# A change to a kernel

A Trainium2 kernel in Tile for eight cores. Each change is traced through the code before it is run; then its result is given, and at the end why.

## The inputs

From the reference program:

~~~python
kernel_name = 'mk_sandwich_d1_jaxref_r8_66b27e'
_drawn_inputs = setup_float32
def setup_float32(seed: int=0):
    np.random.seed(seed)
    _w = jnp.asarray
    def _L0_attn_setup():
        import jax, jax.numpy as jnp
        import numpy as np
        H = 16
        HD = 64
        W = 128
        G = 32
        EPS = 1e-06
        NEG = -1e+30
        key = jax.random.key(0)
        ks = jax.random.split(key, 7)
        B, S, D = (1, 1024, 128)
        inner = H * HD
        s = 0.02
        return {'x': jax.random.normal(ks[0], (B, S, D), jnp.float32), 'norm_w': jnp.ones((D,), jnp.float32), 'w_q': jax.random.normal(ks[1], (D, inner), jnp.float32) * s, 'w_k': jax.random.normal(ks[2], (D, inner), jnp.float32) * s, 'w_v': jax.random.normal(ks[3], (D, inner), jnp.float32) * s, 'w_out': jax.random.normal(ks[4], (inner, D), jnp.float32) * s, 'scorer_w': jax.random.normal(ks[5], (D, 1), jnp.float32) * s, 'scorer_b': jnp.zeros((1,), jnp.float32)}
    _L0_attn_in = _L0_attn_setup()
    def _L0_ffn_setup():
        import jax, jax.numpy as jnp
        import numpy as np
        NUM_EXPERTS = 8
        CAPACITY = 80
        key = jax.random.key(0)
        ks = jax.random.split(key, 5)
        D, E, F = (128, NUM_EXPERTS, 512)
        inputs = jax.random.normal(ks[0], (2, 256, D), dtype=jnp.float32)
        gate_w = jax.random.normal(ks[1], (D, E), dtype=jnp.float32) * 0.02
        gate_b = jnp.zeros((E,), dtype=jnp.float32)
        w1 = jax.random.normal(ks[2], (E, D, F), dtype=jnp.float32) * 0.02
        b1 = jnp.zeros((E, F), dtype=jnp.float32)
        w2 = jax.random.normal(ks[3], (E, F, D), dtype=jnp.float32) * 0.02
        b2 = jnp.zeros((E, D), dtype=jnp.float32)
        return {'inputs': inputs, 'gate_w': gate_w, 'gate_b': gate_b, 'w1': w1, 'b1': b1, 'w2': w2, 'b2': b2}
    _L0_ffn_in = _L0_ffn_setup()
    _d = {'L0_attn_x': _L0_attn_in['x'], 'L0_attn_norm_w': _L0_attn_in['norm_w'], 'L0_attn_w_q': _L0_attn_in['w_q'], 'L0_attn_w_k': _L0_attn_in['w_k'], 'L0_attn_w_v': _L0_attn_in['w_v'], 'L0_attn_w_out': _L0_attn_in['w_out'], 'L0_attn_scorer_w': _L0_attn_in['scorer_w'], 'L0_attn_scorer_b': _L0_attn_in['scorer_b'], 'L0_ffn_gate_w': _L0_ffn_in['gate_w'], 'L0_ffn_gate_b': _L0_ffn_in['gate_b'], 'L0_ffn_w1': _L0_ffn_in['w1'], 'L0_ffn_b1': _L0_ffn_in['b1'], 'L0_ffn_w2': _L0_ffn_in['w2'], 'L0_ffn_b2': _L0_ffn_in['b2']}
    _x0 = _d['L0_attn_x']
    _d['L0_attn_x'] = jax.random.normal(jax.random.fold_in(jax.random.key(0), 1), (1, 2048, 128), dtype=_x0.dtype)
    del _x0
    return _d
def setup_float32(seed=0):
    import zlib
    import numpy as np
    out = dict(_drawn_inputs(seed))
    spreads = {'L0_attn_norm_w': (1.0, 0.2),
     'L0_ffn_gate_b': (0.0, 0.1),
     'L0_ffn_b1': (0.0, 0.1),
     'L0_ffn_b2': (0.0, 0.1)}
    factors = {'L0_attn_w_q': 3.087, 'L0_attn_w_k': 3.775}
    for name, (base, spread) in spreads.items():
        noise = np.random.default_rng([zlib.crc32(name.encode()), seed]).standard_normal(out[name].shape)
        drawn = base * np.exp(spread * noise) if base else spread * noise
        out[name] = jnp.asarray(drawn.astype(out[name].dtype))
    for name, factor in factors.items():
        out[name] = (out[name] * factor).astype(out[name].dtype)
    return out
def setup_inputs():
    return {k: jnp.asarray(v).astype(jnp.bfloat16) for k, v in setup_float32(0).items()}
~~~

## The kernel

This version passes the check below.

~~~python
import concourse.bass as bass
from concourse import mybir
F32 = mybir.dt.float32
F16 = mybir.dt.float16
BF = mybir.dt.bfloat16
I32 = mybir.dt.int32
ALU = mybir.AluOpType
ACTF = mybir.ActivationFunctionType
AX = mybir.AxisListType
GROUPS = [list(range(8))]
NEG = -1.0e30
TINY = 1.1754943508222875e-38
def input_shard_spec():
    return {"L0_attn_x": (None, ("core_a", "core_b", "hbm"), None)}
def kernel(tc, ins, outs):
    nc = tc.nc
    v, s, g, pe, sp = nc.vector, nc.scalar, nc.gpsimd, nc.tensor, nc.sync
    x = ins["L0_attn_x"][0]
    out = outs[0]
    with tc.sbuf_pool(name="sb", bufs=1) as sb, \
         tc.psum_pool(name="pa", bufs=3) as pa, \
         tc.psum_pool(name="pb", bufs=2) as pb, \
         tc.manual_schedule(engines={mybir.EngineType.PE, mybir.EngineType.Activation, mybir.EngineType.DVE}):
        def T(shape, dt, name):
            return sb.tile(shape, dt, name=name)
        def PA(shape, dt=F32):
            return pa.tile(shape, dt, name="A", tag="A")
        def PB(shape, dt=F32):
            return pb.tile(shape, dt, name="B", tag="B")
        def mm(o_, l_, r_, start, stop=True):
            return pe.matmul(o_, lhsT=l_, rhs=r_, start=start, stop=stop, skip_group_check=True)
        xp = T([128, 2, 128], BF, "xp")
        sp.dma_start(out=xp[:], in_=x.rearrange("(p t) d -> p t d", t=2))
        nwc = T([128, 1], BF, "nwc")
        nwr = T([128, 128], BF, "nwr")
        swr = T([128, 128], BF, "swr")
        s.dma_start(out=nwr[:], in_=ins["L0_attn_norm_w"][:].unsqueeze(0).to_broadcast([128, 128]))
        sp.dma_start(out=swr[:], in_=ins["L0_attn_scorer_w"][:, :].rearrange("d o -> o d").to_broadcast([128, 128]))
        s.dma_start(out=nwc[:], in_=ins["L0_attn_norm_w"][:].unsqueeze(1))
        s.preload_act_table_set("natural_log_exp_and_others")
        gw = T([128, 8], BF, "gw")
        sp.dma_start(out=gw[:], in_=ins["L0_ffn_gate_w"][:, :])
        wk = T([128, 1024], BF, "wk")
        wq = T([128, 1024], BF, "wq")
        wv = T([128, 1024], BF, "wv")
        sp.dma_start(out=wk[:], in_=ins["L0_attn_w_k"][:, :])
        s.dma_start(out=wq[:], in_=ins["L0_attn_w_q"][:, :])
        sp.dma_start(out=wv[:], in_=ins["L0_attn_w_v"][:, :])
        gbr = T([128, 8], BF, "gbr")
        wob = T([128, 8, 128], BF, "wob")
        sp.dma_start(out=wob[:], in_=ins["L0_attn_w_out"][:, :].rearrange("(c p) d -> p c d", p=128))
        sp.dma_start(out=gbr[:], in_=ins["L0_ffn_gate_b"][:].unsqueeze(0).to_broadcast([128, 8]))
        b1 = T([128, 512], BF, "b1")
        b2 = T([80, 8, 128], BF, "b2")
        w1 = T([128, 8, 512], BF, "w1")
        w2 = T([128, 8, 4, 128], BF, "w2")
        eps5 = T([128, 1], F32, "eps5")
        g.memset(eps5[:], 1e-5)
        eps11 = T([128, 1], F32, "eps11")
        g.memset(eps11[:], 1e-11)
        warm_r = T([128, 512], F16, "warm_r")
        v.memset(warm_r[:], 0.0)
        one32 = T([128, 128], F32, "one32")
        v.memset(one32[:], 1.0)
        negt = T([128, 256], F32, "negt")
        v.memset(negt[:], -TINY)
        oneh = T([128, 128], F16, "oneh")
        v.memset(oneh[:], 1.0)
        oneb = T([128, 128], BF, "oneb")
        g.memset(oneb[:], 1.0)
        cand = T([16, 2, 66], F32, "cand")
        v.memset(cand[:], 0.0)
        kgbd = T([128, 8, 64], F16, "kgbd")
        v.memset(kgbd[:], 0.0)
        vg = T([128, 4, 65], F16, "vg")
        id32 = T([128, 128], F32, "id32")
        g.affine_select(out=id32[:], in_=one32[:], compare_op=ALU.is_equal, fill=0.0, base=0,
                        pattern=[[1, 128]], channel_multiplier=-1)
        idb = T([128, 128], BF, "idb")
        g.tensor_copy(out=idb[:], in_=id32[:])
        idh = T([128, 128], F16, "idh")
        g.tensor_copy(out=idh[:], in_=id32[:])
        tie = T([128, 2, 256], F32, "tie")
        for t in range(2):
            g.affine_select(out=tie[:, t], in_=negt[:], compare_op=ALU.is_gt, fill=0.0, base=t,
                            pattern=[[-1, 2], [-2, 128]], channel_multiplier=2)
        bias2 = T([128, 1], F32, "bias2")
        g.memset(bias2[:], 2.0)
        def iota32(shape, pattern, base, cm, name, dt=F32):
            t = T(shape, I32, name + "_i")
            g.iota(t[:], pattern=pattern, base=base, channel_multiplier=cm)
            f = T(shape, dt, name)
            g.tensor_copy(out=f[:], in_=t[:])
            return f
        z16 = T([128, 2, 129], F16, "z16")
        li_ = T([128, 2], I32, "li_")
        g.iota(li_[:], pattern=[[1, 2]], base=0, channel_multiplier=2)
        g.tensor_copy(out=z16[:, :, 128], in_=li_[:])
        slot4 = iota32([128, 4, 32], [[0, 4], [1, 32]], 0, 0, "slot4")
        pid_i = T([1, 1], I32, "pid_i")
        wp = PA([128, 512])
        for _ in range(8):
            mm(wp[:], warm_r[:, 0:128], warm_r[:], True)
        def rsqrt(dst, src, scale, bias, name):
            ln = T([128, 2], F32, name)
            s.activation(out=ln[:], in_=src, func=ACTF.Ln, scale=scale, bias=bias)
            s.activation(out=dst, in_=ln[:], func=ACTF.Exp, scale=-0.5)
            return ln
        def stats(src, name):
            st = T([128, 2, 6], F32, name + "_st")
            mv = T([128, 2, 2], F32, name + "_mv")
            for t in range(2):
                v.bn_stats(out=st[:, t], in_=src[:, t])
            for t in range(2):
                v.bn_aggr(out=mv[:, t], in_=st[:, t])
            return mv
        xTp = PA([128, 256], BF)
        for t in range(2):
            pe.transpose(xTp[:, t * 128:(t + 1) * 128], in_=xp[:, t], identity=idb[:])
        mvx = stats(xp, "xp")
        rz = T([128, 2], F32, "rz")
        rsqrt(rz[:], mvx[:, :, 1], 1.0 + 1e-6, eps11[:, 0:1], "lnz")
        rx = T([128, 2], F32, "rx")
        rsqrt(rx[:], mvx[:, :, 1], 1.0, eps5[:, 0:1], "lnrx")
        ws = T([128, 128], F32, "ws")
        v.tensor_tensor(out=ws[:], in0=nwr[:], in1=swr[:], op=ALU.mult)
        nmr = T([128, 2], F32, "nmr")
        jk = [T([128, 256], F32, "jk0"), T([128, 256], F32, "jk1")]
        dot = T([128, 2], F32, "dot")
        for t in range(2):
            v.scalar_tensor_tensor(out=jk[t][:, 0:128], in0=xp[:, t], scalar=mvx[:, t, 0:1], in1=ws[:], op0=ALU.subtract,
                                   op1=ALU.mult, accum_out=dot[:, t:t + 1])
            if t == 0:
                v.scalar_tensor_tensor(out=nmr[:], in0=mvx[:, :, 0], scalar=-1.0, in1=rz[:], op0=ALU.mult, op1=ALU.mult)
        sc = T([128, 2], F32, "sc")
        v.tensor_tensor(out=sc[:], in0=dot[:], in1=rz[:], op=ALU.mult)
        for t in range(2):
            s.activation(out=z16[:, t, 0:128], in_=xp[:, t], func=ACTF.Identity, scale=rz[:, t:t + 1], bias=nmr[:, t:t + 1])
        nw32 = T([128, 1], F32, "nw32")
        v.tensor_copy(out=nw32[:], in_=nwc[:])
        rp1 = PB([128, 256])
        for t in range(2):
            pe.transpose(rp1[:, t * 128:(t + 1) * 128], in_=sc[:, t:t + 1].to_broadcast([128, 128]), identity=id32[:])
        hTp = PB([128, 256], F16)
        for t in range(2):
            pe.transpose(hTp[:, t * 128:(t + 1) * 128], in_=z16[:, t, 0:128], identity=idh[:])
        hT = T([128, 256], F16, "hT")
        gw32 = T([128, 8], F32, "gw32")
        g.tensor_copy(out=gw32[:], in_=gw[:])
        s.activation(out=hT[:].rearrange("d (p t) -> d t p", t=2), in_=hTp[:].rearrange("d (t p) -> d t p", t=2),
                     func=ACTF.Copy, scale=nw32[:, 0:1])
        xT = T([128, 256], BF, "xT")
        s.copy(out=xT[:], in_=xTp[:])
        def ranks(rp, col, name):
            rk = T([128, 2], F32, name)
            for b in range(2):
                rk_i = v.scalar_tensor_tensor(out=jk[b][:].rearrange("p (t q) -> p t q", t=2), in0=rp, scalar=col(b),
                                              in1=tie[:, b].rearrange("p (t q) -> p t q", t=2), op0=ALU.subtract,
                                              op1=ALU.is_gt, accum_out=rk[:, b:b + 1])
            ranks.last = rk_i
            return rk
        pid = g.partition_id()
        g.store(pid_i[0:1, 0:1], pid)
        for _ in range(2):
            mm(wp[:], warm_r[:, 0:128], warm_r[:], True)
        rk1 = ranks(rp1[:].rearrange("p (t q) -> p t q", t=2), lambda b: sc[:, b:b + 1], "rk1")
        oh1 = T([128, 2, 32], F16, "oh1")
        v.tensor_tensor(out=oh1[:], in0=slot4[:, 0].unsqueeze(1).to_broadcast([128, 2, 32]), in1=rk1[:].unsqueeze(2).to_broadcast([128, 2, 32]), op=ALU.is_equal)
        oh1s = T([128, 2, 32], F32, "oh1s")
        v.tensor_tensor(out=oh1s[:], in0=slot4[:, 0].unsqueeze(1).to_broadcast([128, 2, 32]), in1=rk1[:].unsqueeze(2).to_broadcast([128, 2, 32]), op=ALU.is_equal)
        kT = T([128, 8, 256], F16, "kT")
        qT = T([128, 8, 256], F16, "qT")
        va = T([128, 2, 16, 65], F16, "va")
        g.memset(va[:, :, :, 64:65], 1.0)
        zero32 = T([128, 128], F32, "zero32")
        g.memset(zero32[:], 0.0)
        cmask = T([128, 128], BF, "cmask")
        g.affine_select(out=cmask[:], in_=zero32[:], compare_op=ALU.is_ge, fill=NEG,
                        base=0, pattern=[[1, 128]], channel_multiplier=-1)
        cm4 = cmask[:].unsqueeze(1).to_broadcast([128, 4, 128])
        PT = T([128, 2, 2, 2, 512], F16, "PT")
        def project(wt, dst, c4, *evac):
            p = PA([128, 4, 256])
            for c in range(4):
                cc_ = c4 * 4 + c
                mm(p[:, c], wt[:, cc_ * 128:(cc_ + 1) * 128], hT[:], c % 2 == 0)
            n_ = 4 // len(evac)
            es_ = [f(out=dst[:, c4 * 4 + n_ * i:c4 * 4 + n_ * i + n_], in_=p[:, n_ * i:n_ * i + n_]) for i, f in enumerate(evac)]
            if len(es_) == 2:
                tc.declare_no_dep(es_[1].ins, es_[0].ins, reason="separate banks")
        sps = {}
        def score_mm(hf, w):
            p = PA([128, 2, 512])
            sps[hf, w] = p
            for par in range(2):
                mm(p[:, par].rearrange("p (c q) -> p c q", c=4), idb[:], cm4, True, False)
            for c in range(4):
                cc_ = hf * 4 + c
                for par in range(2):
                    sl = slice(64 * par, 64 * par + 64)
                    mm(p[:, par, c * 128:(c + 1) * 128], kT[sl, cc_, w * 128:(w + 1) * 128],
                       qT[sl, cc_, w * 128:(w + 1) * 128], False)
        def score_exp(hf, w):
            s.activation(out=PT[:, w, hf], in_=sps[hf, w][:], func=ACTF.Exp, scale=0.125, bias=bias2[:, 0:1])
        vps = {}
        def value_mm(w):
            p = PA([128, 1024])
            vps[w] = p
            for c in range(2):
                mm(p[:, c * 512:(c + 1) * 512], hT[:, w * 128:(w + 1) * 128], wv[:, c * 512:(c + 1) * 512], True)
        def value_evac(w, c0, c1, evac):
            evac(out=va[:, w, c0:c1, 0:64], in_=vps[w][:].rearrange("p (h d) -> p h d", h=16)[:, c0:c1])
        project(wk, kT, 0, s.copy)
        project(wq, qT, 0, v.tensor_copy, s.copy)
        cpt = PB([128, 512])
        cp = cpt[0:16, 0:260].rearrange("p (b f) -> p b f", b=2)
        n = 0
        for b in range(2):
            for t in range(2):
                mm(cp[:, b, 0:129], oh1[:, t].rearrange("p (s b) -> p b s", b=2)[:, b], z16[:, t], n == 0, t == 1)
                n += 1
        for b in range(2):
            for t in range(2):
                mm(cp[:, b, 129:130], oh1s[:, t].rearrange("p (s b) -> p b s", b=2)[:, b], sc[:, t:t + 1], False, t == 1)
        for t in range(2):
            mm(cpt[:, 320:352], sc[:, t:t + 1].to_broadcast([128, 128]), oh1s[:, t], False, t == 1)
        gpp = PB([128, 3, 8])
        mm(gpp[:, 2], oneb[:], gw[:], True)
        for t in range(2):
            mm(gpp[:, t], xT[:, t * 128:(t + 1) * 128], gw[:], False)
        v.tensor_copy(out=cand[:].bitcast(F16)[:, :, 0:129], in_=cp[:, :, 0:129])
        v.tensor_copy(out=cand[:, :, 65:66], in_=cp[:, :, 129:130])
        candr = T([128, 32], F32, "candr")
        v.tensor_copy(out=candr[:], in_=cpt[:, 320:352])
        evs = T([128, 2, 66], F32, "evs")
        evr = T([128, 8, 32], F32, "evr")
        with tc.collective(replica_groups=GROUPS, shared_outs=[evs[:], evr[:]], sems=1) as cc:
            (recv,) = cc.sems
            inc = cc.remote_dma_broadcast_einops(evs[:].rearrange("p a b -> p (a b)"), cand[:].rearrange("p a b -> p (a b)"),
                                                 remote_sem=recv, repeat="R p f -> S (R p) f")
            inc += cc.remote_dma_broadcast_einops(evr[:], candr[:], remote_sem=recv, repeat="R p f -> S p R f")
            trig = [i for i in nc.cur_bb.bb.instructions if i.engine == mybir.EngineType.Pool][-1]
            cc.wait_inc(recv, inc, acquire=[evs[:], evr[:]])
        sg = T([128, 8], F32, "sg")
        v.tensor_copy(out=sg[:], in_=gpp[:, 2])
        nX8 = T([128, 2, 8], F32, "nX8")
        for t in range(2):
            v.scalar_tensor_tensor(out=nX8[:, t], in0=sg[:], scalar=mvx[:, t, 0:1], in1=gpp[:, t], op0=ALU.mult, op1=ALU.subtract)
        pid_f = T([1, 1], F32, "pid_f")
        v.tensor_copy(out=pid_f[:], in_=pid_i[:])
        project(wk, kT, 1, v.tensor_copy)
        project(wq, qT, 1, s.copy)
        score_mm(0, 0)
        score_exp(0, 0)
        pidp = PB([128, 1])
        mm(pidp[:], one32[0:1, :], pid_f[:], True)
        own = T([128, 1], F32, "own")
        v.tensor_copy(out=own[:], in_=pidp[:])
        with tc.issue_after(trig):
            pc_i = T([128, 1], I32, "pc_i")
            g.iota(pc_i[:], pattern=[[0, 1]], base=0, channel_multiplier=1)
            sb_i = T([128, 1], I32, "sb_i")
            v.tensor_scalar(out=sb_i[:], in0=pc_i[:], scalar1=4, scalar2=8, op0=ALU.arith_shift_right, op1=ALU.arith_shift_left)
            sb_f = T([128, 1], F32, "sb_f")
            v.tensor_copy(out=sb_f[:], in_=sb_i[:])
            rel = T([128, 1], F32, "rel")
            v.scalar_tensor_tensor(out=rel[:], in0=own[:], scalar=-256.0, in1=sb_f[:], op0=ALU.mult, op1=ALU.add)
            posq = iota32([128, 256], [[1, 256]], 0, 0, "posq")
            g.memset(vg[:, :, 64:65], 1.0)
            ev = evs[:].bitcast(F16)
            rows = evr[:].rearrange("p r (q b) -> p b (r q)", b=2)
            rk2 = ranks(rows, lambda b: evs[:, b, 65:66], "rk2")
            rank2_i = ranks.last
            score_mm(0, 1)
            score_exp(0, 1)
            value_mm(0)
            oh2 = T([128, 2, 4, 32], F16, "oh2")
            v.tensor_tensor(out=oh2[:].rearrange("p b j k -> p b (j k)"),
                            in0=slot4[:].rearrange("p j k -> p (j k)").unsqueeze(1).to_broadcast([128, 2, 128]),
                            in1=rk2[:].unsqueeze(2).to_broadcast([128, 2, 128]), op=ALU.is_equal)
            gi = T([128, 2], F16, "gi")
            v.tensor_scalar(out=gi[:], in0=ev[:, :, 128], scalar1=rel[:, 0:1], scalar2=None, op0=ALU.add)
            score_mm(1, 0)
            score_exp(1, 0)
            hgp = PB([128, 33])
            for b in range(2):
                mm(hgp[:, 0:32], ev[:, b, 0:128], oh2[:, b, 0], b == 0, b == 1)
            for b in range(2):
                mm(hgp[:, 32:33], oh2[:, b].rearrange("p j k -> p (j k)"), gi[:, b:b + 1], False, b == 1)
            value_evac(0, 0, 4, v.tensor_copy)
            score_mm(1, 1)
            score_exp(1, 1)
            hg = T([128, 32], F16, "hg")
            v.tensor_scalar(out=hg[:], in0=hgp[:, 0:32], scalar1=nw32[:, 0:1], scalar2=None, op0=ALU.mult)
            gic = T([128, 1], F32, "gic")
            v.tensor_copy(out=gic[:], in_=hgp[:, 32:33])
            gmask = T([128, 256], BF, "gmask")
            v.tensor_scalar(out=gmask[:], in0=posq[:], scalar1=gic[:, 0:1], scalar2=NEG, op0=ALU.is_lt, op1=ALU.mult)
            value_evac(0, 4, 8, v.tensor_copy)
            kgp = PB([128, 8, 32])
            for c in range(8):
                mm(kgp[:, c], wk[:, c * 128:(c + 1) * 128], hg[:], c == 0)
            vgp = PB([128, 4, 64])
            wv4 = wv[:].rearrange("p (a g b d) -> p a b g d", a=2, g=4, b=2)
            for j in range(4):
                mm(vgp[32 * j:32 * j + 32], hg[:], wv4[:, j // 2, j % 2], True)
            v.tensor_copy(out=kgbd[0:64, :, 0:32], in_=kgp[0:64])
            v.tensor_copy(out=kgbd[64:128, :, 32:64], in_=kgp[64:128])
            PG = T([128, 4, 256], F16, "PG")
            gm2 = gmask[:].unsqueeze(1).to_broadcast([128, 2, 256])
            pgp = PA([128, 4, 256])
            for hf in range(2):
                mm(pgp[:, 2 * hf:2 * hf + 2], idb[:], gm2, True, False)
            for gg in range(4):
                for k in range(2):
                    mm(pgp[64 * k:64 * k + 64, gg], kgbd[:, gg + 4 * k], qT[:, gg + 4 * k], False)
            for w in range(2):
                sl = slice(w * 128, w * 128 + 128)
                s.activation(out=PG[:, :, sl], in_=pgp[:, :, sl], func=ACTF.Exp, scale=0.125, bias=bias2[:, 0:1])
            v.tensor_copy(out=vg[:, :, 0:64], in_=vgp[:])
            value_evac(0, 8, 16, v.tensor_copy)
            value_mm(1)
            value_evac(1, 0, 16, s.copy)
            o16 = T([128, 2, 1024], F16, "o16")
            rl = T([128, 2, 4, 4], F32, "rl")
            oT = T([128, 8, 256], F16, "oT")
            pvt = {}
            pva = {}
            def pv_local(hf, w):
                if (hf, w) == (1, 0):
                    pvt[hf, w] = [PB([128, 260]), PB([128, 260])]
                else:
                    p = pva[hf, w] = PA([128, 2, 512])
                    pvt[hf, w] = [p[:, 0], p[:, 1]]
                for k in range(2):
                    for gg in range(4):
                        mm(pvt[hf, w][k][:, gg * 65:gg * 65 + 65], PT[:, w, hf, k, gg * 128:gg * 128 + 128], va[:, w, 8 * hf + 2 * gg + k], gg == 0, False)
            def pv_global(hf, w):
                for gg in range(4):
                    for k in range(2):
                        j = 2 * hf + k
                        sl = slice(32 * j, 32 * j + 32)
                        mm(pvt[hf, w][k][:, gg * 65:gg * 65 + 65], PG[sl, gg, w * 128:(w + 1) * 128], vg[sl, gg], False)
            def parts(hf, w):
                o_ = o16[:, w, hf * 512:(hf + 1) * 512].rearrange("p (g k d) -> p k g d", g=4, k=2)
                r_ = rl[:, w, hf * 2:hf * 2 + 2]
                if (hf, w) == (1, 0):
                    for k in range(2):
                        yield pvt[hf, w][k][:].rearrange("p (g d) -> p g d", g=4), r_[:, k], o_[:, k]
                else:
                    pv = pva[hf, w][:, :, 0:260].rearrange("p k (g d) -> p k g d", g=4)
                    yield pv, r_, o_
            def recip(hf, w):
                for pv, r_, o_ in parts(hf, w):
                    v.reciprocal(out=r_, in_=pv[..., 64])
            def normalise(hf, w):
                for pv, r_, o_ in parts(hf, w):
                    v.tensor_tensor(out=o_, in0=pv[..., 0:64], in1=r_.unsqueeze(len(r_.shape)).to_broadcast(list(o_.shape)), op=ALU.mult)
            def flip(hf, w, evac):
                if len(evac) == 2:
                    tp = PA([128, 2, 1024], F16)[:, :, 0:256].rearrange("p a (c q) -> p a c q", c=2)
                    for c in range(4):
                        cc_ = hf * 4 + c
                        pe.transpose(tp[:, c // 2, c % 2], in_=o16[:, w, cc_ * 128:(cc_ + 1) * 128], identity=idh[:])
                    es_ = [f(out=oT[:, hf * 4 + 2 * i:hf * 4 + 2 * i + 2, w * 128:(w + 1) * 128], in_=tp[:, i]) for i, f in enumerate(evac)]
                    tc.declare_no_dep(es_[1].ins, es_[0].ins, reason="separate banks")
                    return
                tp = (PA if (hf, w) == (0, 0) else PB)([128, 4, 128], F16)
                for c in range(4):
                    cc_ = hf * 4 + c
                    pe.transpose(tp[:, c], in_=o16[:, w, cc_ * 128:(cc_ + 1) * 128], identity=idh[:])
                evac[0](out=oT[:, hf * 4:hf * 4 + 4, w * 128:(w + 1) * 128], in_=tp[:])
            xc = T([128, 2, 128], F32, "xc")
            for t in range(2):
                g.tensor_scalar(out=xc[:, t], in0=xp[:, t], scalar1=mvx[:, t, 0:1], scalar2=None, op0=ALU.subtract)
            lnx = T([128, 2, 128], F32, "lnx")
            for t in range(2):
                g.tensor_scalar(out=lnx[:, t], in0=xc[:, t], scalar1=rx[:, t:t + 1], scalar2=None, op0=ALU.mult)
            vxe = T([128, 2], F32, "vxe")
            v.tensor_scalar(out=vxe[:], in0=mvx[:, :, 1], scalar1=1.0 + 1e-5, scalar2=None, op0=ALU.add)
            pv_local(0, 0)
            pv_local(1, 0)
            pv_global(0, 0)
            pv_global(1, 0)
            recip(0, 0)
            recip(1, 0)
            normalise(0, 0)
            normalise(1, 0)
            oT2 = oT[:].rearrange("p c (q t) -> p c t q", t=2)
            def project_out(hf):
                for t in range(2):
                    for c in range(4 * hf, 4 * hf + 4):
                        mm(a[:, t], oT2[:, c, t], wob[:, c], False, c == 7)
            pv_local(0, 1)
            pv_global(0, 1)
            recip(0, 1)
            normalise(0, 1)
            flip(0, 0, [s.copy])
            pv_local(1, 1)
            pv_global(1, 1)
            recip(1, 1)
            normalise(1, 1)
            flip(1, 0, [s.copy])
            a_ = PA([128, 2, 512])
            a = a_[:, :, 0:128]
            for t in range(2):
                mm(a[:, t], id32[:], lnx[:, t], True, False)
            flip(0, 1, [s.copy])
            flip(1, 1, [s.copy, v.tensor_copy])
            project_out(0)
            project_out(1)
            ew = T([128, 8], F32, "ew")
            for e in range(8):
                g.memset(ew[:, e:e + 1], 2.0 ** -e)
            triI = T([128, 128], F16, "triI")
            g.affine_select(out=triI[:], in_=oneh[:], compare_op=ALU.is_ge, fill=0.0,
                            base=0, pattern=[[1, 128]], channel_multiplier=-1)
            triS = T([128, 128], F16, "triS")
            g.affine_select(out=triS[:], in_=oneh[:], compare_op=ALU.is_gt, fill=0.0,
                            base=0, pattern=[[1, 128]], channel_multiplier=-1)
            eoff = T([128, 2, 8], F16, "eoff")
            eo_i = T([128, 2, 8], I32, "eo_i")
            g.iota(eo_i[:], pattern=[[0, 2], [256, 8]], base=-1, channel_multiplier=0)
            eo_f = T([128, 2, 8], F32, "eo_f")
            g.tensor_copy(out=eo_f[:], in_=eo_i[:])
            g.tensor_scalar(out=eoff[:], in0=eo_f[:], scalar1=1.0 / 128.0, scalar2=None, op0=ALU.mult)
            cslot = iota32([128, 8, 80], [[256, 8], [1, 80]], 0, 0, "cslot", F16)
            prow = iota32([128, 8], [[256, 8]], 0, 1, "prow")
            e256 = iota32([128, 8], [[256, 8]], 0, 0, "e256")
            rid = iota32([128, 8, 8], [[1, 8], [0, 8]], 0, 0, "rid")
            rlow = T([128, 8, 8], F32, "rlow")
            g.tensor_scalar(out=rlow[:], in0=rid[:], scalar1=own[:, 0:1], scalar2=None, op0=ALU.is_lt)
            g.memset(b1[:], 0.0)
            sp.dma_start(out=b2[:], in_=ins["L0_ffn_b2"][:, :].unsqueeze(0).to_broadcast([80, 8, 128]))
            sp.dma_start(out=b1[0:8], in_=ins["L0_ffn_b1"][:, :])
            after = mybir.DependencyInfo(mybir.DependencyClass.Sync, mybir.DependencyReason.DATA)
            for h in range(4):
                ld = sp.dma_start(out=w1[:, 2 * h:2 * h + 2], in_=ins["L0_ffn_w1"][2 * h:2 * h + 2].rearrange("e d f -> d e f"))
                tc.add_manual_dep(ld.ins, rank2_i.ins.name, after, reason="leave the queues to the exchange")
            for h in range(4):
                ld = sp.dma_start(out=w2[:, 2 * h:2 * h + 2], in_=ins["L0_ffn_w2"][2 * h:2 * h + 2].rearrange("e (p c) d -> p e c d", c=4))
                tc.add_manual_dep(ld.ins, rank2_i.ins.name, after, reason="leave the queues to the exchange")
            selx = T([128, 640], F16, "selx")
            sely = T([128, 640], F16, "sely")
            g.memset(selx[:], 1.0)
            g.affine_select(out=sely[:], in_=selx[:], compare_op=ALU.is_ge, fill=0.0, base=0,
                            pattern=[[1, 640]], channel_multiplier=-80)
            g.affine_select(out=selx[:], in_=sely[:], compare_op=ALU.is_ge, fill=0.0, base=79,
                            pattern=[[-1, 640]], channel_multiplier=80)
        as_ = T([128, 2, 128], F32, "as_")
        sta = T([128, 2, 6], F32, "sta")
        mva = T([128, 2, 2], F32, "mva")
        c1_ = s.copy(out=as_[:, 1], in_=a[:, 1])
        b0_ = v.bn_stats(out=sta[:, 0], in_=a[:, 0])
        c0_ = s.copy(out=as_[:, 0], in_=a[:, 0])
        b1_ = v.bn_stats(out=sta[:, 1], in_=a[:, 1])
        tc.declare_no_dep(b0_.ins, c1_.ins, reason="separate banks")
        tc.declare_no_dep(b1_.ins, c0_.ins, reason="separate banks")
        for t in range(2):
            v.bn_aggr(out=mva[:, t], in_=sta[:, t])
        wp = PB([128, 512])
        for k in range(1):
            mm(wp[:], warm_r[:, 0:128], warm_r[:], True)
        aTp = PB([128, 256])
        for t in (1, 0):
            pe.transpose(aTp[:, t * 128:(t + 1) * 128], in_=as_[:, t], identity=id32[:])
        aT = T([128, 256], F32, "aT")
        s.copy(out=aT[:], in_=aTp[:])
        ra = T([128, 2], F32, "ra")
        lna = rsqrt(ra[:], mva[:, :, 1], 1.0, eps5[:, 0:1], "lna")
        ra2 = T([128, 2], F32, "ra2")
        s.activation(out=ra2[:], in_=lna[:], func=ACTF.Exp, scale=-1.0)
        gap = PB([128, 2, 8])
        for t in range(2):
            mm(gap[:, t], aT[:, t * 128:(t + 1) * 128], gw32[:], t == 0)
        c2 = T([128, 2], F32, "c2")
        for t in range(2):
            v.scalar_tensor_tensor(out=jk[t][:, 0:128], in0=a[:, t], scalar=2.0 / 128.0, in1=xc[:, t], op0=ALU.mult, op1=ALU.mult,
                                   accum_out=c2[:, t:t + 1])
        v1 = T([128, 2], F32, "v1")
        v2 = T([128, 2], F32, "v2")
        v.scalar_tensor_tensor(out=v2[:], in0=ra2[:], scalar=-1e-5, in1=vxe[:], op0=ALU.mult, op1=ALU.add)
        v.tensor_tensor(out=v1[:], in0=c2[:], in1=ra[:], op=ALU.mult)
        v.tensor_tensor(out=v1[:], in0=v1[:], in1=v2[:], op=ALU.add)
        r1 = T([128, 2], F32, "r1")
        rsqrt(r1[:], v1[:], 1.0, 0.0, "lnr")
        s.preload_act_table_set("gelu_apprx_tanh_and_others")
        ng = T([128, 2, 8], F32, "ng")
        nL = T([128, 2, 8], F32, "nL")
        for t in range(2):
            v.scalar_tensor_tensor(out=ng[:, t], in0=sg[:], scalar=mva[:, t, 0:1], in1=gap[:, t], op0=ALU.mult, op1=ALU.subtract)
        for t in range(2):
            v.scalar_tensor_tensor(out=nL[:, t], in0=ng[:, t], scalar=ra[:, t:t + 1], in1=nX8[:, t], op0=ALU.mult, op1=ALU.add)
        u = T([128, 2, 128], F32, "u")
        nb = T([128, 2], F32, "nb")
        nbr = T([128, 2], F32, "nbr")
        nlg = T([128, 2, 8], F32, "nlg")
        def u_(t):
            v.scalar_tensor_tensor(out=u[:, t], in0=a[:, t], scalar=ra[:, t:t + 1], in1=xc[:, t], op0=ALU.mult, op1=ALU.add)
        v.scalar_tensor_tensor(out=nb[:], in0=mva[:, :, 0], scalar=-1.0, in1=ra[:], op0=ALU.mult, op1=ALU.mult)
        for t in range(2):
            v.scalar_tensor_tensor(out=nlg[:, t], in0=nL[:, t], scalar=r1[:, t:t + 1], in1=gbr[:], op0=ALU.mult, op1=ALU.subtract)
        v.tensor_tensor(out=nbr[:], in0=nb[:], in1=r1[:], op=ALU.mult)
        u_(0)
        mn = T([128, 2], F32, "mn")
        v.tensor_reduce(out=mn[:], in_=nlg[:], axis=AX.X, op=ALU.min)
        eqw = T([128, 2, 8], F32, "eqw")
        e2 = T([128, 2], F32, "e2")
        for t in range(2):
            v.scalar_tensor_tensor(out=eqw[:, t], in0=nlg[:, t], scalar=mn[:, t:t + 1], in1=ew[:], op0=ALU.is_equal, op1=ALU.mult,
                                   accum_out=e2[:, t:t + 1])
        m1 = T([128, 2, 8], F16, "m1")
        for t in range(2):
            v.tensor_scalar(out=m1[:, t], in0=eqw[:, t], scalar1=2.0, scalar2=e2[:, t:t + 1], op0=ALU.mult, op1=ALU.is_gt)
        u_(1)
        t16 = T([128, 2, 128], F16, "t16")
        for t in range(2):
            s.activation(out=t16[:, t], in_=u[:, t], func=ACTF.Identity, scale=r1[:, t:t + 1], bias=nbr[:, t:t + 1])
        w1v = w1[:].rearrange("p e (f c) -> p e c f", c=4)
        b1v = b1[:].rearrange("p (f c) -> p c f", c=4)
        hh = T([128, 4, 4, 160], F16, "hh")
        yb = T([128, 8, 128], F16, "yb")
        hps = [None] * 4
        def bias1(u_):
            hps[u_] = PA([128, 2, 512])
            for c in range(4):
                mm(hps[u_][:, c // 2, (c % 2) * 160:(c % 2) * 160 + 160], b1v[:, c], selx[:, u_ * 160:(u_ + 1) * 160], c % 2 == 0, False)
        def ffn1(u_):
            for c in range(4):
                for k in range(2):
                    e = 2 * u_ + k
                    o0 = (c % 2) * 160 + k * 80
                    mm(hps[u_][:, c // 2, o0:o0 + 80], w1v[:, e, c], xd[:, e * 80:(e + 1) * 80], False)
            s.activation(out=hh[:, u_].rearrange("p (a b) n -> p a (b n)", a=2), in_=hps[u_][:, :, 0:320], func=ACTF.Gelu_apprx_tanh)
        def ffn2(u_):
            y2 = (PB if u_ == 0 else PA)([128, 2, 128])
            for k in range(2):
                e = 2 * u_ + k
                for c in range(4):
                    mm(y2[0:80, k], hh[:, u_, c, k * 80:(k + 1) * 80], w2[:, e, c], k == 0 and c == 0, c == 3)
            e0 = 2 * u_
            v.tensor_tensor(out=yb[0:80, e0:e0 + 2], in0=y2[0:80], in1=b2[:, e0:e0 + 2], op=ALU.add)
        bias1(0)
        bias1(1)
        for k in range(5):
            mm(wp[:], warm_r[:, 0:128], warm_r[:], True)
        cum = PB([128, 2, 8])
        mm(cum[:], oneh[:], eoff[:], True, False)
        mm(cum[:, 0], triI[:], m1[:, 0], False, False)
        mm(cum[:, 1], triI[:], m1[:, 0], False, False)
        mm(cum[:, 0], triS[:], m1[:, 1], False)
        mm(cum[:, 1], triI[:], m1[:, 1], False)
        cnt = PB([128, 8])
        for t in range(2):
            mm(cnt[:], oneh[:], m1[:, t], t == 0, t == 1)
        slot = T([128, 2], F32, "slot")
        for t in range(2):
            v.scalar_tensor_tensor(out=jk[t][:, 0:8], in0=cum[:, t], scalar=1.0, in1=m1[:, t], op0=ALU.mult, op1=ALU.mult,
                                   accum_out=slot[:, t:t + 1])
        oh = T([128, 2, 640], F16, "oh")
        cs_ = cslot[:].rearrange("p e j -> p (e j)")
        xd = T([128, 640], F16, "xd")
        for hf in range(2):
            for t in range(2):
                sl = slice(hf * 320, hf * 320 + 320)
                v.tensor_scalar(out=oh[:, t, sl], in0=cs_[:, sl], scalar1=slot[:, t:t + 1], scalar2=None, op0=ALU.is_equal)
        cnts = T([128, 8], F32, "cnts")
        v.tensor_copy(out=cnts[:], in_=cnt[:])
        for hf in range(2):
            xdp = PB([128, 320])
            for t in range(2):
                mm(xdp[:], t16[:, t], oh[:, t, hf * 320:(hf + 1) * 320], t == 0, t == 1)
            if hf:
                v.tensor_copy(out=xd[:, 320:640], in_=xdp[:])
            else:
                s.copy(out=xd[:, 0:320], in_=xdp[:])
        call = T([128, 8, 8], F32, "call")
        with tc.collective(replica_groups=GROUPS, shared_outs=[call[:]], sems=1) as cc:
            (recv,) = cc.sems
            inc = cc.remote_dma_broadcast_einops(call[:], cnts[:], remote_sem=recv, repeat="R p f -> S p R f")
            trig2 = [i for i in nc.cur_bb.bb.instructions if i.engine == mybir.EngineType.Pool][-1]
            cc.wait_inc(recv, inc, acquire=[call[:]])
        ffn1(0)
        ffn1(1)
        srp = PB([128, 256])
        for t in range(2):
            pe.transpose(srp[:, t * 128:(t + 1) * 128], in_=slot[:, t:t + 1].to_broadcast([128, 128]), identity=id32[:])
        srow = T([128, 256], F16, "srow")
        v.tensor_copy(out=srow[:], in_=srp[:])
        bias1(2)
        ffn1(2)
        cb = T([128, 8, 256], F16, "cb")
        with tc.issue_after(trig2):
            x1 = T([128, 2, 128], F32, "x1")
            for t in range(2):
                g.tensor_scalar(out=x1[:, t], in0=u[:, t], scalar1=nb[:, t:t + 1], scalar2=mvx[:, t, 0:1], op0=ALU.add, op1=ALU.add)
            for e in range(8):
                eng = g if e in (6, 7) else v
                eng.tensor_scalar(out=cb[0:80, e], in0=srow[0:80], scalar1=prow[0:80, e:e + 1], scalar2=None, op0=ALU.is_equal)
        bias1(3)
        ffn1(3)
        s.preload_act_table_set("natural_log_exp_and_others")
        d = T([128, 2, 8], F32, "d")
        v.tensor_tensor(out=d[:], in0=nlg[:], in1=mn[:].unsqueeze(2).to_broadcast([128, 2, 8]), op=ALU.subtract)
        ex = T([128, 2, 8], F32, "ex")
        s.activation(out=ex[:], in_=d[:], func=ACTF.Exp, scale=-1.0)
        ffn2(0)
        ffn2(1)
        cl = T([128, 8, 8], F32, "cl")
        v.tensor_tensor(out=cl[:], in0=call[:], in1=rlow[:], op=ALU.mult)
        off = T([128, 8], F32, "off")
        v.tensor_reduce(out=off[:], in_=cl[:].rearrange("p r e -> p e r"), axis=AX.X, op=ALU.add)
        ffn2(2)
        yp = PB([128, 2, 128])
        def combine(es_):
            for e in es_:
                for t in range(2):
                    mm(yp[:, t], cb[0:80, e, t * 128:(t + 1) * 128], yb[0:80, e], t == 0 and e == 0, e == 7)
        ffn2(3)
        combine(range(2))
        combine(range(2, 8))
        v.tensor_tensor(out=off[:], in0=off[:], in1=e256[:], op=ALU.subtract)
        gps = T([128, 2], F32, "gps")
        for t in range(2):
            v.scalar_tensor_tensor(out=jk[t][:, 0:8], in0=off[:], scalar=slot[:, t:t + 1], in1=m1[:, t], op0=ALU.add, op1=ALU.mult,
                                   accum_out=gps[:, t:t + 1])
        es = T([128, 2], F32, "es")
        v.tensor_reduce(out=es[:], in_=ex[:], axis=AX.X, op=ALU.add)
        epsg = T([128, 2], F32, "epsg")
        v.scalar_tensor_tensor(out=epsg[:], in0=es[:], scalar=1e-5, in1=es[:], op0=ALU.mult, op1=ALU.mult)
        keep = T([128, 2], F32, "keep")
        v.tensor_scalar(out=keep[:], in0=gps[:], scalar1=79.5, scalar2=None, op0=ALU.is_lt)
        mvy = stats(yp, "y")
        lny = T([128, 2], F32, "lny")
        for t in range(2):
            s.activation(out=lny[:, t:t + 1], in_=mvy[:, t, 1:2], func=ACTF.Ln, scale=1.0, bias=epsg[:, t:t + 1])
        ry = T([128, 2], F32, "ry")
        s.activation(out=ry[:], in_=lny[:], func=ACTF.Exp, scale=-0.5)
        yc = T([128, 2, 128], F32, "yc")
        ob = T([128, 2, 128], BF, "ob")
        for t in range(2):
            v.tensor_scalar(out=yc[:, t], in0=yp[:, t], scalar1=mvy[:, t, 0:1], scalar2=keep[:, t:t + 1],
                            op0=ALU.subtract, op1=ALU.mult)
        for t in range(2):
            v.scalar_tensor_tensor(out=ob[:, t], in0=yc[:, t], scalar=ry[:, t:t + 1], in1=x1[:, t], op0=ALU.mult, op1=ALU.add)
        oall = T([128, 8, 256], BF, "oall")
        with tc.collective(replica_groups=GROUPS, shared_outs=[oall[:]], sems=1) as cc:
            (recv,) = cc.sems
            inc = cc.remote_dma_broadcast_einops(oall[:], ob[:].rearrange("p t d -> p (t d)"), remote_sem=recv, repeat="R p f -> S p R f")
            cc.wait_inc(recv, inc, acquire=[oall[:]])
        sp.dma_start(out=out[0].rearrange("(r p t) d -> p r (t d)", r=8, t=2), in_=oall[:])
~~~

## The check

Each version is built for the chip and then run in the instruction-level simulator with its race detector on. The run must end, and the outputs must be finite and agree with the reference within bounds. A version can fail by a data race, a semaphore race, a deadlock, NaN or inf, wrong values, a read of memory that it has not written, or a refusal by the build. The simulator fills memory that was never written with NaN and refuses most reads of bytes that still belong to an earlier tile. Tile gives a tile its slot at its first write; tiles of one tag take their slots in the order in which the code first writes them, while other ready work may be reordered; a deadlock over slots is found when the kernel is built.

## Change 1, to the kernel above

~~~diff
--- before.py
+++ after.py
@@ -9,6 +9,8 @@
 AX = mybir.AxisListType
 GROUPS = [list(range(8))]
 NEG = -1.0e30
+RL_LO = 1.0 / 6.0e4
+RL_HI = 1.0 / 0.05
 TINY = 1.1754943508222875e-38
 def input_shard_spec():
     return {"L0_attn_x": (None, ("core_a", "core_b", "hbm"), None)}
@@ -406,9 +408,85 @@
             for t in range(2):
                 mm(a[:, t], id32[:], lnx[:, t], True, False)
             flip(0, 1, [s.copy])
+            okc = T([128, 2], F32, "okc")
+            rlf = rl[:].rearrange("p w k g -> p (w k g)")
+            v.scalar_tensor_tensor(out=jk[0][:, 0:32], in0=rlf, scalar=RL_LO, in1=rlf, op0=ALU.max, op1=ALU.is_equal,
+                                   accum_out=okc[:, 0:1])
+            v.scalar_tensor_tensor(out=jk[1][:, 0:32], in0=rlf, scalar=RL_HI, in1=rlf, op0=ALU.min, op1=ALU.is_equal,
+                                   accum_out=okc[:, 1:2])
             flip(1, 1, [s.copy, v.tensor_copy])
+            okp = PB([128, 1])
+            for k in range(2):
+                mm(okp[0:1], okc[:, k:k + 1], one32[:, 0:1], k == 0, k == 1)
+            bad = T([1, 1], I32, "bad")
+            v.tensor_scalar(out=bad[:], in0=okp[0:1], scalar1=-1.0, scalar2=float(2 * 128 * 32), op0=ALU.mult, op1=ALU.add)
             project_out(0)
             project_out(1)
+            engs = (mybir.EngineType.PE, mybir.EngineType.Activation, mybir.EngineType.DVE)
+            unsafe = nc.values_load(bad[0:1, 0:1], engines=engs, min_val=0, max_val=2 * 128 * 32,
+                                    skip_runtime_bounds_check_because="a count of at most 2 * 128 * 32")
+            fba = PA([128, 2, 512])
+            fbb = PB([128, 256])
+            fbt = PB([128, 4, 128], F16)
+            nmx = T([128, 2], F32, "nmx")
+            sm = T([128, 4], F32, "sm")
+            sms = T([128, 2], F32, "sms")
+            mq = T([128, 160], F32, "mq")
+            sS = T([128, 2, 160], F32, "sS")
+            kcat = T([128, 8, 160], F16, "kcat")
+            p16 = T([128, 2, 128], F16, "p16")
+            g16 = T([128, 128], F16, "g16")
+            pT = T([128, 3, 128], F16, "pT")
+            def shifted(w):
+                ws_ = slice(w * 128, w * 128 + 128)
+                v.memset(g16[:], 0.0)
+                v.tensor_copy(out=kcat[:, :, 0:128], in_=kT[:, :, ws_])
+                for k in range(2):
+                    sl = slice(64 * k, 64 * k + 64)
+                    v.tensor_copy(out=kcat[sl, :, 128:160], in_=kgbd[sl, :, 32 * k:32 * k + 32])
+                mm(fbb[:, 0:128], cmask[:], idb[:], True)
+                mm(fbb[:, 128:160], gmask[:, ws_], idb[:, 0:32], False)
+                s.copy(out=mq[:], in_=fbb[:, 0:160])
+                for c in range(8):
+                    for k in range(2):
+                        sl = slice(64 * k, 64 * k + 64)
+                        mm(fba[:, k, 0:160], qT[sl, c, ws_], kcat[sl, c], True)
+                    v.tensor_tensor(out=sS[:], in0=fba[:, :, 0:160], in1=mq[:].unsqueeze(1).to_broadcast([128, 2, 160]), op=ALU.add)
+                    v.tensor_reduce(out=nmx[:], in_=sS[:], axis=AX.X, op=ALU.max)
+                    v.tensor_scalar(out=nmx[:], in0=nmx[:], scalar1=-0.125, scalar2=None, op0=ALU.mult)
+                    for k in range(2):
+                        s.activation(out=p16[:, k], in_=sS[:, k, 0:128], func=ACTF.Exp, scale=0.125, bias=nmx[:, k:k + 1],
+                                     accum_out=sm[:, k:k + 1])
+                        g0 = 64 * (c // 4) + 32 * k
+                        s.activation(out=g16[:, g0:g0 + 32], in_=sS[:, k, 128:160], func=ACTF.Exp, scale=0.125, bias=nmx[:, k:k + 1],
+                                     accum_out=sm[:, 2 + k:3 + k])
+                    v.tensor_tensor(out=sms[:], in0=sm[:, 0:2], in1=sm[:, 2:4], op=ALU.add)
+                    v.reciprocal(out=sms[:], in_=sms[:])
+                    for k in range(2):
+                        pe.transpose(fbt[:, k], in_=p16[:, k], identity=idh[:])
+                    pe.transpose(fbt[:, 2], in_=g16[:], identity=idh[:])
+                    s.copy(out=pT[:], in_=fbt[:, 0:3])
+                    for k in range(2):
+                        j = 2 * (c // 4) + k
+                        js = slice(32 * j, 32 * j + 32)
+                        mm(fbb[:, 0:64], pT[:, k], va[:, w, 2 * c + k, 0:64], True, False)
+                        mm(fbb[:, 0:64], pT[js, 2], vg[js, c % 4, 0:64], False)
+                        v.tensor_scalar(out=o16[:, w, c * 128 + k * 64:c * 128 + k * 64 + 64], in0=fbb[:, 0:64],
+                                        scalar1=sms[:, k:k + 1], scalar2=None, op0=ALU.mult)
+            with tc.If(unsafe != 0, preferred_fallthrough_block=False):
+                shifted(0)
+            with tc.If(unsafe != 0, preferred_fallthrough_block=False):
+                shifted(1)
+                for w in range(2):
+                    for hf in range(2):
+                        for c in range(4):
+                            cc_ = hf * 4 + c
+                            pe.transpose(fbt[:, c], in_=o16[:, w, cc_ * 128:(cc_ + 1) * 128], identity=idh[:])
+                        s.copy(out=oT[:, hf * 4:hf * 4 + 4, w * 128:(w + 1) * 128], in_=fbt[:])
+                for t in range(2):
+                    mm(a[:, t], id32[:], lnx[:, t], True, False)
+                project_out(0)
+                project_out(1)
             ew = T([128, 8], F32, "ew")
             for e in range(8):
                 g.memset(ew[:, e:e + 1], 2.0 ** -e)
~~~

### Trace

1. The hunks in order.
 - Constants `RL_LO` (1/60000) and `RL_HI` (20).
 - After `flip(0, 1, ...)`: `okc` [128,2] F32, `rlf` as a view of `rl`, and two `v.scalar_tensor_tensor` writing `jk[0]`, `jk[1]` and `okc`.
 - After `flip(1, 1, ...)`: `okp` (pool pb, tag B), two matmuls, and `bad` [1,1] I32.
 - After `project_out`: `values_load` on PE, Activation and DVE. Tiles `fba` (tag A), `fbb` and `fbt` (tag B), and nine SBUF tiles.
 - `shifted(w)` and two `tc.If` blocks on `unsafe != 0`. The second also rewrites `oT` and `a`.

2. Are all bytes of `rlf` written before the first new read? `rl` is [128,2,4,4], so 32 values per partition. `recip(hf, w)` writes `rl[:, w, hf * 2:hf * 2 + 2]`. Call (0,0) fills w=0, k 0..1; (1,0) fills w=0, k 2..3 by two reciprocals through `parts`; (0,1) and (1,1) fill w=1. All four calls precede `flip(0, 1, ...)` in the text, and DVE keeps that order under `manual_schedule`. No value is left at the NaN fill. The read after write on DVE is a tracked tile dependency, so Tile supplies the semaphore.

3. Does the test count correctly? First trip: `max(r, RL_LO) == r` gives 1 when r >= RL_LO. Second: `min(r, RL_HI) == r` gives 1 when r <= RL_HI. The comparison is fp32 against the same fp32 value, so rounding plays no part. The same accumulator form sums ones in `ranks`, so each `okc` column is 32 when every value is in range. The scratch `jk[b][:, 0:32]` fits in 256 columns. Its last readers or writers were `ranks` on DVE; its next writer is the `c2` loop on DVE. Closed.

4. `mm(okp[0:1], okc[:, k:k + 1], one32[:, 0:1], k == 0, k == 1)`: K=128, M=1, N=1, both operands F32 in SBUF starting at partition 0. The first trip starts the group at 128*32 = 4096; the second adds 4096, making 8192. These integers are small and exact. `bad` is -8192 + `float(2 * 128 * 32)` = 0, converted to I32. DVE reads one PSUM tensor at partition 0, the only partition written, and writes SBUF. Legal and initialised.

5. Is the count really zero with these inputs? A denominator must lie in [0.05, 60000]. The q weights have spread 0.0617 and k 0.0755. A normalised row of 128 gives q spread near 0.70 and k near 0.85. A 64-term score then spreads by about 4.8, or 0.6 after the 0.125 scale, somewhat more through `norm_w`. With `bias2` = 2 a single-term row (row 0 sees itself) is about e^2 = 7.4; falling under 0.05 would need a scaled score below -5, some eight deviations away. The top is at most 128 + 32 terms, about 160 * 7.4 * 1.2 = 1400, far under 60000. So `unsafe` is 0 and neither block runs. The printed inputs make this a strong estimate rather than an exact bound.

6. Could `okp` close a wait cycle? Tag B has two slots. First writes run `flip(1, 0)`, `flip(0, 1)`, `okp`. `okp` takes the slot of `flip(1, 0)`, freed by its `s.copy`. PE order: transposes of (0,1), of (1,1), `okp` matmuls, `project_out`. DVE order: two `okc` writes, half of the (1,1) evacuation, then `bad`. The `okc` writes need only `rl`; the evacuation needs transposes already ahead on PE; `bad` needs `okp`. Each wait points to something earlier. Closed.

7. Slots for `fba`, `fbb`, `fbt`. These are requested at `PA`/`PB` but take slots at first writes inside the first `If`: `fbb`, then `fba`, then `fbt`. Tag B: `fbb` takes the slot of `flip(0, 1)`, released by an ACT copy; `fbt` takes that of `okp`, released after `bad`. Tag A has three slots of two banks: `a_` is live, `flip(1, 1)` has been evacuated, one remains for `fba`. The next B writer is the warm-up `wp`, after the second `If`, the last use of both. The next A tiles, `bias1(0)` and `bias1(1)`, use two slots beside `a_`, leaving exactly three. PSUM stays at 3*2 + 2*1 = 8 banks. No slot cycle.

8. Can a branch not taken leave a later wait short? Later `wp`, `c1_`, `b0_` and the FFN depend on accesses of `fbb`, `fbt`, `fba` and `a` inside the blocks. Tile schedules each `If` as one unit and generates its semaphores; how it balances the counts on the skipped side is not printed. All instructions inside are on PE, ACT and DVE, exactly the engines in `engs`, so Pool and SP need no value of `unsafe`. No Pool or DMA instruction stands in either block.

9. The condition load: `bad` is an I32 SBUF word written by DVE, read by three sequencers after `project_out(1)`. It is an ordinary tracked read. Bounds 0..8192 hold the value. `bad` is never rewritten, so no write races with the readers.

10. Block boundary effects. `trig` was collected before the branch, while Pool work such as `ew`, `triI` and `rlow` now follows it, still under `issue_after(trig)`. That asks for an edge to an instruction ahead of the `If` blocks, and Pool's order there is the code's order. `trig2` scans `nc.cur_bb` after its own broadcast is emitted, so the last Pool instruction is in the current block. `add_manual_dep` to `rank2_i` likewise points backward. Whether the builder accepts such edges across the `If` blocks is not visible; direction is sound.

11. Build legality of the skipped code.
 - `cmask` and `gmask` against `idb` are BF with BF, K=128, outputs 128 and 32 columns of one bank.
 - `qT[sl, c, ws_]` and `kcat[sl, c]` are F16 with matching start partitions 0 or 64, 160 columns into banks 0 and 1 of `fba`.
 - Transposes keep F16 into `fbt`: 4*128*2 = 1024 bytes, within a bank.
 - `pT[js, 2]` and `vg[js, ...]` share starts 0/32/64/96, as the Trainium skill's tensor engine page requires of row tiles.
 - `mq` is SBUF, so `sS` has one PSUM input.
 - No GPSIMD touches PSUM.

12. Would the skipped path be sensible? For c=0, k=1, j=1 and the head is 1; for c=7, k=1, j=3 and the head is 15, matching `va` and `vg`. `gmask` columns give query by slot through the identity. `g16` is zeroed, and each 32-row slice is rewritten before use. The final `mm(a[:, t], id32[:], lnx[:, t], True, False)` restarts the sum before `project_out`. Names `a`, `lnx`, `oT2` exist by then.

13. SBUF growth is about 6 KiB (`kcat` 2560, `sS` 1280, `pT` 768, `mq` 640, `p16` 512, `g16` 256). The large existing tiles are w1, w2, PT at 8 KiB each and several of 4 KiB, well short of 208 KiB. Closed.

14. Weighing. No certain fault was found. With these inputs the branch is expected to fall through, leaving `a` unchanged. The riskiest new access is the control read of `bad`, closed by `float(2 * 128 * 32)` equalling the matmul count. The remaining risk is the builder's handling of tiles and edges across the two `If` blocks, a refusal or a missing ordering. The forecast is a pass.

Verdict before the run: it passes the check (chance of passing: 73 in 100).

### Result

The version passed the check.

## Why change 1 passed

A near version deadlocked:

~~~text
concourse.bass_interp.DeadlockException: Deadlock detected!
Tile A_593 (needed by I-584, BassTileConditionalBlock from kernel.py::477) is waiting for a slot of tag 'A' (without tag= or offset=, a tile's tag is its name) of pool 'pa' (bufs=3); only 1 of that tag's slots is held (by A_530), but this control-flow block can't start until as many are free as its body uses.
If the tiles on a line above must be live at the same time, raise bufs= for their tag or give some of them another tag.
Core 0, ins I-793, BassTileConditionalBlock from kernel.py::479 deadlocked waiting for instruction I-683, InstMatmult from kernel.py::467 to complete in instruction I-793
[cut]
~~~

From that version to this one:

~~~diff
--- before.py
+++ after.py
@@ -426,4 +426,7 @@
             unsafe = nc.values_load(bad[0:1, 0:1], engines=engs, min_val=0, max_val=2 * 128 * 32,
                                     skip_runtime_bounds_check_because="a count of at most 2 * 128 * 32")
+            fba = PA([128, 2, 512])
+            fbb = PB([128, 256])
+            fbt = PB([128, 4, 128], F16)
             nmx = T([128, 2], F32, "nmx")
             sm = T([128, 4], F32, "sm")
@@ -442,14 +445,12 @@
                     sl = slice(64 * k, 64 * k + 64)
                     v.tensor_copy(out=kcat[sl, :, 128:160], in_=kgbd[sl, :, 32 * k:32 * k + 32])
-                mp = PB([128, 160])
-                mm(mp[:, 0:128], cmask[:], idb[:], True)
-                mm(mp[:, 128:160], gmask[:, ws_], idb[:, 0:32], False)
-                s.copy(out=mq[:], in_=mp[:])
+                mm(fbb[:, 0:128], cmask[:], idb[:], True)
+                mm(fbb[:, 128:160], gmask[:, ws_], idb[:, 0:32], False)
+                s.copy(out=mq[:], in_=fbb[:, 0:160])
                 for c in range(8):
-                    sp_ = PA([128, 2, 512])
                     for k in range(2):
                         sl = slice(64 * k, 64 * k + 64)
-                        mm(sp_[:, k, 0:160], qT[sl, c, ws_], kcat[sl, c], True)
-                    v.tensor_tensor(out=sS[:], in0=sp_[:, :, 0:160], in1=mq[:].unsqueeze(1).to_broadcast([128, 2, 160]), op=ALU.add)
+                        mm(fba[:, k, 0:160], qT[sl, c, ws_], kcat[sl, c], True)
+                    v.tensor_tensor(out=sS[:], in0=fba[:, :, 0:160], in1=mq[:].unsqueeze(1).to_broadcast([128, 2, 160]), op=ALU.add)
                     v.tensor_reduce(out=nmx[:], in_=sS[:], axis=AX.X, op=ALU.max)
                     v.tensor_scalar(out=nmx[:], in0=nmx[:], scalar1=-0.125, scalar2=None, op0=ALU.mult)
@@ -462,16 +463,14 @@
                     v.tensor_tensor(out=sms[:], in0=sm[:, 0:2], in1=sm[:, 2:4], op=ALU.add)
                     v.reciprocal(out=sms[:], in_=sms[:])
-                    tp = PB([128, 3, 128], F16)
                     for k in range(2):
-                        pe.transpose(tp[:, k], in_=p16[:, k], identity=idh[:])
-                    pe.transpose(tp[:, 2], in_=g16[:], identity=idh[:])
-                    s.copy(out=pT[:], in_=tp[:])
+                        pe.transpose(fbt[:, k], in_=p16[:, k], identity=idh[:])
+                    pe.transpose(fbt[:, 2], in_=g16[:], identity=idh[:])
+                    s.copy(out=pT[:], in_=fbt[:, 0:3])
                     for k in range(2):
                         j = 2 * (c // 4) + k
                         js = slice(32 * j, 32 * j + 32)
-                        op_ = PB([128, 64])
-                        mm(op_[:], pT[:, k], va[:, w, 2 * c + k, 0:64], True, False)
-                        mm(op_[:], pT[js, 2], vg[js, c % 4, 0:64], False)
-                        v.tensor_scalar(out=o16[:, w, c * 128 + k * 64:c * 128 + k * 64 + 64], in0=op_[:],
+                        mm(fbb[:, 0:64], pT[:, k], va[:, w, 2 * c + k, 0:64], True, False)
+                        mm(fbb[:, 0:64], pT[js, 2], vg[js, c % 4, 0:64], False)
+                        v.tensor_scalar(out=o16[:, w, c * 128 + k * 64:c * 128 + k * 64 + 64], in0=fbb[:, 0:64],
                                         scalar1=sms[:, k:k + 1], scalar2=None, op0=ALU.mult)
             with tc.If(unsafe != 0, preferred_fallthrough_block=False):
@@ -481,5 +480,8 @@
                 for w in range(2):
                     for hf in range(2):
-                        flip(hf, w, [s.copy])
+                        for c in range(4):
+                            cc_ = hf * 4 + c
+                            pe.transpose(fbt[:, c], in_=o16[:, w, cc_ * 128:(cc_ + 1) * 128], identity=idh[:])
+                        s.copy(out=oT[:, hf * 4:hf * 4 + 4, w * 128:(w + 1) * 128], in_=fbt[:])
                 for t in range(2):
                     mm(a[:, t], id32[:], lnx[:, t], True, False)
~~~

The riskiest place is the PSUM slots at the two `tc.If` blocks. The rule, stated by the message: a control-flow block "can't start until as many are free as its body uses".

The near version called `sp_ = PA([128, 2, 512])` in each of the eight trips of `shifted`. Only one of three tag-A slots was held, by A_530 (likely `a_`), so two were free; that was still not enough, and the block I-584 could not start. The message also has I-793, the other block, waiting for I-683, a matmul from line 467; that I-683 lies in I-584's body is likely from the numbers, but is not stated.

The passing version calls `fba = PA(...)`, `fbb = PB(...)` and `fbt = PB(...)` once, before the blocks, and reuses them. The first body then needs one A slot and two B slots. `a_` leaves two A slots free; both B slots come free once `flip(0, 1)` and `okp` have been read. The second block reuses the same three tiles, its `flip` calls (one of which took `PA`) being replaced by transposes into `fbt`.

The values stay right because `bad` is 8192 minus the count, likely 0, so `a` keeps the first `project_out` result. The arms' arithmetic is then likely not run.

On a chip. No chip run of this version is shown, and a pass in the simulator leaves that open.

The trace in hindsight. Step 7 decided it: it counted one `fba` and two tag-B tiles, but argued from write order and lacked the message's rule that the block waits for all its slots at the start. Its "one remains for fba" is false: `a_` holds one of three and `flip(1, 1)` is evacuated, so two are free. Step 12's "each 32-row slice is rewritten" is false of `g16`: `g16[:, g0:g0+32]` is 32 columns, which become rows only in `pT`. Steps 8 and 10 left unseen builder behaviour open; the pass settles for the checker that the blocks and edges build, and that they order the path that ran. Step 10's "Pool's order there is the code's order" is unsupported: `tc.manual_schedule` names PE, Activation and DVE, not Pool, whose ready work may be reordered. Step 5 is an estimate, and the pass does not show that the arms are right.

To carry over. When PSUM tiles are used inside a Tile `If`, count per tag the slots its whole body takes against those free when the block starts; tiles made once outside and reused keep that count small.
